# A change to a kernel

A Trainium2 kernel in raw Bass. Each change is traced through the code before it is run; then its result is given, and at the end why.

## The inputs

From the reference program:

~~~python
kernel_name = 'mk_conv_seq_d2_conv_nhwc512_r2_66afb5'
~~~

The reference program's inputs, by name, type and shape:

~~~text
x: float32 [2, 32, 32, 256]
L0_conv_gamma: float32 [256]
L0_conv_beta: float32 [256]
L0_conv_wq: float32 [256, 256]
L0_conv_bq: float32 [256]
L0_conv_wk: float32 [256, 256]
L0_conv_bk: float32 [256]
L0_conv_wv: float32 [256, 256]
L0_conv_bv: float32 [256]
L0_conv_wp: float32 [256, 256]
L0_conv_bp: float32 [256]
L1_conv_gn_gamma: float32 [256]
L1_conv_gn_beta: float32 [256]
L1_conv_wq: float32 [256, 256]
L1_conv_bq: float32 [256]
L1_conv_wk: float32 [256, 256]
L1_conv_bk: float32 [256]
L1_conv_wv: float32 [256, 256]
L1_conv_bv: float32 [256]
L1_conv_wo: float32 [256, 256]
L1_conv_bo: float32 [256]
~~~

## The kernel

This version passes the check below. Parts that the changes do not touch are left out, as marked.

~~~python
from contextlib import ExitStack
import concourse.bass as bass
from concourse import mybir
F32 = mybir.dt.float32
F32R = mybir.dt.float32r
ALU = mybir.AluOpType
ACT = mybir.ActivationFunctionType
AX_X = mybir.AxisListType.X
P = 128
GROUPS = 32
EPS = (1e-5, 1e-6)
BANK = 512
VECTORS = ("gamma", "beta", "bv", "bq", "bk", "bp")
WIDE = VECTORS[3:]
def two_attention_layers(nc, x, layers, vectors, out):
    IMAGES, N, C = x.shape
    LAYERS = len(layers)
    UNITS = IMAGES * LAYERS
    KC = C // P
    NB = N // P
    HALVES = N // BANK
    CHUNKS = UNITS * HALVES
    QB = BANK // P
    SQ = 32
    BLOCKS = BANK // SQ
    QUARTERS = P // SQ
    PER_GROUP = C // GROUPS
    WX = C + 2
    VX = 2 * C + 2
    SCALE = C ** -0.5
    NV = len(VECTORS)
    NR = NB // 2
    TQ = KC * HALVES
    RING = 6
    TILES = 12
    P_TILES = 16
    assert C == 256 and N == 1024 and IMAGES == 2 and LAYERS == 2
    x_rows = x.rearrange("b (k p) c -> b p k c", k=NB)
    vectors_of_layer = vectors.rearrange("(a l v) c -> a l v c", a=1, v=NV)
    out_rows = out.rearrange("b (k p) c -> b p k c", k=NB)
    def tile_of(c, kb):
        return (c * NB + kb) % TILES
    def exp_of(c, kb):
        return (c * NB + kb) % P_TILES
    ring_order = [("t", 0, h, k) for h in range(HALVES) for k in range(KC)]
# ... lines 46 to 50 left out
    for u in range(1, UNITS):
# ... lines 52 to 55 left out
        ring_order += [("O", 2 * u - 1, j) for j in range(2, QB)]
        ring_order += [("S", 2 * u + 1, kb) for kb in range(NB)]
        if u < UNITS - 1:
            ring_order += [("O", 2 * u, j) for j in range(2)]
            ring_order += [("t", u + 1, 0, k) for k in range(KC)]
            ring_order += [("O", 2 * u, j) for j in range(2, QB)]
        else:
            ring_order += [("O", 2 * u, j) for j in range(QB)]
    ring_order += [("O", CHUNKS - 1, j) for j in range(QB)]
    ring_place = {tile: n for n, tile in enumerate(ring_order)}
    with ExitStack() as ctx:
        def sb(name, shape, dt=F32, stack=ctx):
            return stack.enter_context(nc.sbuf_tensor(name, shape, dt))
        def ps(name):
            return ctx.enter_context(nc.psum_tensor(name, [P, BANK], F32))
        def sem(name):
            return ctx.enter_context(nc.semaphore(name))
        ident = sb("ident", [P, P])
        group_mean = sb("group_mean", [P, P])
        minus_half = sb("minus_half", [P, KC])
        xnat = sb("xnat", [P, IMAGES, NB, C])
# ... lines 77 to 82 left out
        att = sb("att", [P, LAYERS, NATT])
        eps = sb("eps", [P, LAYERS])
        out_bias = sb("out_bias", [P, LAYERS, C])
        xraw = sb("xraw", [P, KC, N])
        xn_hi = sb("xn_hi", [P, KC, N], F32R)
        xn_lo = sb("xn_lo", [P, KC, N], F32R)
        t_hi = sb("t_hi", [P, KC, N], F32R)
        t_lo = sb("t_lo", [P, KC, N], F32R)
        V = [sb(f"V{i}", [P, NB, VX], F32R) for i in range(2)]
        w_row = sb("w_row", [P, NB])
        R = sb("R", [P, BANK])
# ... lines 94 to 98 left out
        S = sb("S", [P, TILES, BANK])
# ... lines 100 to 125 left out
        ring = [ps(f"ring{i}") for i in range(RING)]
        X = ps("X")
        Z = ps("Z")
        def bank_of(*tile):
            return ring[ring_place[tile] % RING]
        ld_x = [[sem(f"ld_x{b}_{r}") for r in range(NR)] for b in range(IMAGES)]
        ld_w = {(l, k): sem(f"ld_{k}{l}") for l in range(LAYERS) for k in ("wq", "wk", "wv", "wp")}
        ld_vec = sem("ld_vec")
        ld_wide = [sem(f"ld_wide{l}") for l in range(LAYERS)]
        stored = sem("stored")
        po_const = sem("po_const")
# ... lines 137 to 145 left out
        pe_xT = sem("pe_xT")
# ... lines 147 to 155 left out
        ac_xT = sem("ac_xT")
# ... lines 157 to 166 left out
        dv_Wx = sem("dv_Wx")
        dv_ob = sem("dv_ob")
        dv_att = sem("dv_att")
        dv_bn = sem("dv_bn")
        dv_stat = sem("dv_stat")
        dv_xn = sem("dv_xn")
        dv_xl = sem("dv_xl")
# ... lines 174 to 182 left out
        dv_O = sem("dv_O")
        AGGR, DEV, DEV2, VARC, VARE, R0SQ, RERR, RSTD, GAIN, GMUL, SHIFT = range(1, 12)
        STAT = SHIFT
        def count_R(c, kb):
            return c * (NB - 1) + kb
        block = ctx.enter_context(nc.Block())
        @block.sync
        def _(sp):
            def load_image(b):
                for r in range(NR):
                    sp.dma_start(xnat[:, b, 2 * r:2 * r + 2, :], x_rows[b, :, 2 * r:2 * r + 2, :]
                                 ).then_inc(ld_x[b][r], 16)
            def load_weights(l, names):
                for name in names:
                    sp.dma_start(w_raw[l, name][:], layers[l][name].rearrange("(k p) d -> p k d", p=P)
                                 ).then_inc(ld_w[l, name], 16)
            def load_wide(l):
                at = VECTORS.index(WIDE[0])
                sp.dma_start(wide[:, l], vectors_of_layer[:, l, at:at + len(WIDE), :].to_broadcast([P, len(WIDE), C])
                             ).then_inc(ld_wide[l], 16)
            load_weights(0, ("wq", "wk"))
            load_image(0)
            load_weights(0, ("wv", "wp"))
            load_weights(1, ("wq", "wk"))
            load_wide(0)
            load_weights(1, ("wv", "wp"))
            load_wide(1)
            load_image(1)
            for u in range(UNITS - IMAGES, UNITS):
                for i in range(NB):
                    sp.wait_ge(dv_O, u * NB + i + 1)
                    sp.dma_start(out_rows[u % IMAGES, :, i, :], xnat[:, u % IMAGES, i, :]).then_inc(stored, 16)
            sp.wait_ge(stored, 16 * IMAGES * NB)
        @block.gpsimd
        def _(pool):
            nc.gpsimd.memset(ident[:], 1.0).then_inc(po_const, 1)
            nc.gpsimd.memset(group_mean[:], 1.0 / PER_GROUP).then_inc(po_const, 1)
            pool.wait_ge(po_const, 2)
            nc.gpsimd.affine_select(out=ident[:], in_=ident[:], compare_op=ALU.is_equal, fill=0.0, base=0,
                                    pattern=[[-1, P]], channel_multiplier=1).then_inc(po_const, 1)
            gv = group_mean[:, :].rearrange("p (g j) -> p g j", j=PER_GROUP)
            nc.gpsimd.affine_select(out=gv, in_=gv, compare_op=ALU.is_ge, fill=0.0, base=0,
                                    pattern=[[-PER_GROUP, P // PER_GROUP], [0, PER_GROUP]],
                                    channel_multiplier=1).then_inc(po_const, 1)
            pool.wait_ge(po_const, 4)
            nc.gpsimd.affine_select(out=gv, in_=gv, compare_op=ALU.is_ge, fill=0.0, base=PER_GROUP - 1,
                                    pattern=[[PER_GROUP, P // PER_GROUP], [0, PER_GROUP]],
                                    channel_multiplier=-1).then_inc(po_const, 1)
            def power(v):
                pool.wait_ge(dv_stat, v * STAT + VARE)
                nc.gpsimd.tensor_tensor(r0[:], var_e[:], minus_half[:], ALU.pow).then_inc(po_r0, 1)
            def residual(u, i):
                pool.wait_ge(pe_xT, u * NR + i // 2 + 1)
                rows = xnat[:, u % IMAGES, i, :]
                nc.gpsimd.tensor_tensor(rows, rows, out_bias[:, u // IMAGES, :], ALU.add).then_inc(po_resid, 1)
            def p_low(c, kb):
                pool.wait_ge(ac_P, c * NB + kb + 1)
                nc.gpsimd.tensor_tensor(P_lo[:, exp_of(c, kb), :], S[:, tile_of(c, kb), :],
                                        P_hi[:, exp_of(c, kb), :].bitcast(F32), ALU.subtract).then_inc(po_P, 1)
            pool.wait_ge(dv_const, 1)
            pool.wait_ge(dv_vec, 1)
            for l in range(LAYERS):
                nc.gpsimd.tensor_copy(wkT_bk[:, l, :, C], vec_cols[:, :, l * NV + VECTORS.index("bk")]
                                      ).then_inc(po_bk, 1)
            power(0)
            pool.wait_ge(dv_ob, 1)
            for u in range(UNITS):
                for i in range(NB):
                    residual(u, i)
                if u == 0:
                    power(1)
                for kb in range(NB):
                    p_low(2 * u, kb)
                if 0 < u < UNITS - 1:
                    power(u + 1)
                for kb in range(NB):
                    p_low(2 * u + 1, kb)
        @block.scalar
        def _(act):
            act.dma_start(vec_rows[:], vectors).then_inc(ld_vec, 16)
            def raw_rows(v, r, bank):
                act.wait_ge(pe_xT, v * NR + r + 1)
                if v:
                    act.wait_ge(dv_xl, v * TQ)
                nc.scalar.copy(xraw[:, :, 2 * r * P:2 * (r + 1) * P], bank[:, :].rearrange("p (k n) -> p k n", k=KC)
                               ).then_inc(ac_xT, 1)
            def weight_transposed(l, n):
                bank, dst = ((ring[4], wqT[:, l]), (ring[5], wkT_bk[:, l, :, 0:C]), (X, wvT[:, l]))[n]
                act.wait_ge(pe_wT, 3 * l + n + 1)
                nc.scalar.copy(dst, bank[:, :].rearrange("p (k c) -> p k c", k=KC)).then_inc(ac_wT, 1)
            def A_high(l, k):
                bank = ring[4 * l + k]
                act.wait_ge(pe_A, KC * l + k + 1)
                nc.scalar.activation(A_hi[:, l, k, :], bank[:, 0:C], ACT.Identity, scale=SCALE)
                nc.scalar.activation(Wx_hi[:, l, k, C:C + 1], bank[:, C:C + 1], ACT.Identity, scale=SCALE
                                     ).then_inc(ac_A, 1)
            def Wx_high(l, k):
                bank = ring[2 + k][:, 0:C] if l == 0 else X[:, k * C:(k + 1) * C]
                act.wait_ge(pe_Wx, KC * l + (k + 1 if l == 0 else KC))
                nc.scalar.copy(Wx_hi[:, l, k, 0:C], bank).then_inc(ac_Wx, 1)
            def normalise(v, q):
                h, k = divmod(q, KC)
                act.wait_ge(dv_stat, v * STAT + SHIFT)
                cols = slice(h * BANK, (h + 1) * BANK)
                nc.scalar.activation(xraw[:, k, cols], xraw[:, k, cols], ACT.Identity, bias=shift[:, k:k + 1],
                                     scale=gain[:, k:k + 1]).then_inc(ac_xn, 1)
            def xn_high(v, q):
                h, k = divmod(q, KC)
                if v:
                    act.wait_ge(pe_S, v * 2 * NB)
                if v == 1:
                    act.wait_ge(ac_xn, q + 1)
                else:
                    act.wait_ge(dv_xn, (v - (v > 1)) * TQ + q + 1)
                cols = slice(h * BANK, (h + 1) * BANK)
                nc.scalar.copy(xn_hi[:, k, cols], xraw[:, k, cols]).then_inc(ac_xh, 1)
            weight_transposed(0, 0)
            weight_transposed(0, 1)
            for r in range(NR):
                raw_rows(0, r, ring[2 + r % 2])
                if r == 1:
                    A_high(0, 0)
            A_high(0, 1)
# ... lines 306 to 316 left out
            xn_high(0, 3)
            def t_high(u, h, k):
                act.wait_ge(pe_t, u * TQ + h * KC + k + 1)
                nc.scalar.activation(t_hi[:, k, h * BANK:(h + 1) * BANK], bank_of("t", u, h, k)[:], ACT.Identity,
                                     bias=att[:, u // IMAGES, U0 + k:U0 + k + 1]).then_inc(ac_t, 1)
            def v_high(u, m):
                if u >= 2:
                    act.wait_ge(pe_O, 2 * (u - 1) * QB)
                act.wait_ge(pe_V, u * NB + m + 1)
                nc.scalar.copy(V[u % 2][:, m, 0:C], bank_of("V", u, m)[:, 0:C]).then_inc(ac_V, 1)
            def score_copy(c, kb):
                if c * NB + kb >= TILES:
                    act.wait_ge(po_P, c * NB + kb - TILES + 1)
                act.wait_ge(pe_S, c * NB + kb + 1)
                nc.scalar.copy(S[:, tile_of(c, kb), :], bank_of("S", c, kb)[:]).then_inc(ac_S, 1)
            def exponentials(c, kb):
                if c > 1:
                    act.wait_ge(pe_O, (c - 1) * QB)
                act.wait_ge(dv_D, c * NB + kb + 1)
                tile = tile_of(c, kb)
                nc.scalar.activation(P_hi[:, exp_of(c, kb), :], S[:, tile, :], ACT.Exp)
                nc.scalar.activation(S[:, tile, :], S[:, tile, :], ACT.Exp).then_inc(ac_P, 1)
# ... lines 339 to 342 left out
                Wx_high(1, k)
            for kb in range(NB):
                score_copy(0, kb)
                if kb < NR:
                    raw_rows(1, kb, Z)
            for m in range(NB):
                v_high(0, m)
            for kb in range(NB):
# ... lines 351 to 366 left out
            for u in range(1, UNITS):
# ... lines 368 to 372 left out
                        exponentials(before, 6 + m // 3)
                for kb in range(NB):
                    score_copy(first, kb)
                    if more and kb in (3, 6):
                        raw_rows(u + 1, kb // 3 - 1, Z)
                for kb in range(NB):
                    if kb in (3, 4):
                        t_high(u, 1, kb - 3)
                    if more and kb == 6:
                        raw_rows(u + 1, 2, Z)
                    exponentials(first, kb)
                for kb in range(NB):
                    score_copy(second, kb)
                    if kb == 0 and more:
                        raw_rows(u + 1, 3, Z)
                if more:
                    for q in range(TQ):
                        xn_high(u + 1, q)
                for kb in range(6):
                    if more and kb in (2, 3):
                        t_high(u + 1, 0, kb - 2)
                    exponentials(second, kb)
            for kb in range(6, NB):
                exponentials(CHUNKS - 1, kb)
        @block.vector
        def _(dve):
# ... lines 399 to 406 left out
            last.then_inc(dv_const, 1)
            dve.wait_ge(dv_const, 1)
            def statistics_of(v, r):
                dve.wait_ge(ac_xT, v * NR + r + 1)
                for k in range(KC):
                    last = nc.vector.bn_stats(bn[:, k, r, :], xraw[:, k, 2 * r * P:2 * (r + 1) * P])
                last.then_inc(dv_bn, 1)
            def A_low(l, k):
                bank = ring[4 * l + k]
                dve.wait_ge(ac_A, KC * l + k + 1)
                nc.vector.scalar_tensor_tensor(A_lo[:, l, k, :], bank[:, 0:C], SCALE,
                                               A_hi[:, l, k, :].bitcast(F32), ALU.mult, ALU.subtract)
                nc.vector.scalar_tensor_tensor(Wx_lo[:, l, k, C:C + 1], bank[:, C:C + 1], SCALE,
                                               Wx_hi[:, l, k, C:C + 1].bitcast(F32), ALU.mult, ALU.subtract
                                               ).then_inc(dv_A, 1)
            def Wx_low(l, k):
                bank = ring[2 + k][:, 0:C] if l == 0 else X[:, k * C:(k + 1) * C]
                dve.wait_ge(ac_Wx, KC * l + (k + 1 if l == 0 else KC))
                nc.vector.tensor_tensor(Wx_lo[:, l, k, 0:C], bank, Wx_hi[:, l, k, 0:C].bitcast(F32), ALU.subtract
                                        ).then_inc(dv_Wx, 1)
            def attention_vector(l, n):
                bq, bk = (wide[:, l, WIDE.index(name), :] for name in ("bq", "bk"))
                dve.wait_ge(ld_wide[l], 16)
                nc.vector.tensor_tensor_reduce(out=products[:, l, n, :], in0=w_raw[l, "wk"][:, n, :] if n < KC else bk,
                                               in1=bq, scale=SCALE, scalar=0.0, op0=ALU.mult, op1=ALU.add,
                                               accum_out=att[:, l, n:n + 1]).then_inc(dv_att, 1)
            def output_bias(l):
                dve.wait_ge(ld_wide[l], 16)
                dve.wait_ge(pe_ob, LAYERS)
                nc.vector.tensor_tensor(out_bias[:, l, :], Z[:, l * C:(l + 1) * C], wide[:, l, WIDE.index("bp"), :],
                                        ALU.add).then_inc(dv_ob, 1)
            def channel_statistics(v):
                dve.wait_ge(dv_bn, v * NR + NR)
                for k in range(KC):
                    last = nc.vector.bn_aggr(mv[:, k, :], bn[:, k, :, :].rearrange("p b s -> p (b s)"))
                last.then_inc(dv_stat, 1)
            def group_deviation(v):
                at = v * STAT
                dve.wait_ge(pe_gm, v + 1)
                nc.vector.tensor_copy(gmean[:], Z[:, 0:KC])
                dve.wait_ge(dv_stat, at + AGGR)
                nc.vector.tensor_tensor(dev[:], mv[:, :, 0], Z[:, 0:KC], ALU.subtract).then_inc(dv_stat, 1)
                dve.wait_ge(dv_stat, at + DEV)
                nc.vector.tensor_tensor(dev2[:], dev[:], dev[:], ALU.mult).then_inc(dv_stat, 1)
                dve.wait_ge(dv_stat, at + DEV2)
                nc.vector.tensor_tensor(var_c[:], dev2[:], mv[:, :, 1], ALU.add).then_inc(dv_stat, 1)
            def variance(v):
                dve.wait_ge(pe_gv, v + 1)
                nc.vector.tensor_scalar(var_e[:], Z[:, 0:KC], eps[:, v // IMAGES:v // IMAGES + 1], None, ALU.add
                                        ).then_inc(dv_stat, 1)
            def affine_map(v):
                at = v * STAT
                gamma, beta = (vec_cols[:, :, (v // IMAGES) * NV + n] for n in range(2))
                dve.wait_ge(po_r0, v + 1)
                nc.vector.tensor_tensor(r0sq[:], r0[:], r0[:], ALU.mult).then_inc(dv_stat, 1)
                dve.wait_ge(dv_stat, at + R0SQ)
                nc.vector.scalar_tensor_tensor(r_err[:], r0sq[:], -0.5, var_e[:], ALU.mult, ALU.mult
                                               ).then_inc(dv_stat, 1)
                dve.wait_ge(dv_stat, at + RERR)
                nc.vector.scalar_tensor_tensor(rstd[:], r_err[:], 1.5, r0[:], ALU.add, ALU.mult).then_inc(dv_stat, 1)
                dve.wait_ge(dv_stat, at + RSTD)
                nc.vector.tensor_tensor(gain[:], rstd[:], gamma, ALU.mult).then_inc(dv_stat, 1)
                dve.wait_ge(dv_stat, at + GAIN)
                nc.vector.tensor_tensor(gain_mean[:], gain[:], gmean[:], ALU.mult).then_inc(dv_stat, 1)
                dve.wait_ge(dv_stat, at + GMUL)
                nc.vector.tensor_tensor(shift[:], beta, gain_mean[:], ALU.subtract).then_inc(dv_stat, 1)
            def normalise(v, quarters=range(TQ)):
                dve.wait_ge(dv_stat, v * STAT + SHIFT)
                for q in quarters:
                    h, k = divmod(q, KC)
                    cols = slice(h * BANK, (h + 1) * BANK)
                    nc.vector.tensor_scalar(xraw[:, k, cols], xraw[:, k, cols], gain[:, k:k + 1], shift[:, k:k + 1],
                                            ALU.mult, ALU.add).then_inc(dv_xn, 1)
            def xn_low(v, q):
                h, k = divmod(q, KC)
                cols = slice(h * BANK, (h + 1) * BANK)
                dve.wait_ge(ac_xh, v * TQ + q + 1)
                nc.vector.tensor_tensor(xn_lo[:, k, cols], xraw[:, k, cols], xn_hi[:, k, cols].bitcast(F32),
                                        ALU.subtract).then_inc(dv_xl, 1)
# ... lines 486 to 506 left out
            def t_low(u, h, k):
                dve.wait_ge(ac_t, u * TQ + h * KC + k + 1)
                cols = slice(h * BANK, (h + 1) * BANK)
                nc.vector.scalar_tensor_tensor(t_lo[:, k, cols], bank_of("t", u, h, k)[:],
                                               att[:, u // IMAGES, U0 + k:U0 + k + 1],
                                               t_hi[:, k, cols].bitcast(F32), ALU.add, ALU.subtract).then_inc(dv_t, 1)
            def v_low(u, m):
                bank = bank_of("V", u, m)
                dve.wait_ge(ac_V, u * NB + m + 1)
                nc.vector.tensor_tensor(V[u % 2][:, m, C + 2:VX], bank[:, 0:C], V[u % 2][:, m, 0:C].bitcast(F32),
                                        ALU.subtract)
                nc.vector.tensor_scalar(w_row[:, m:m + 1], bank[:, C:C + 1], att[:, u // IMAGES, D0:D0 + 1], None,
                                        ALU.add).then_inc(dv_V, 1)
            def running_max(c, kb):
                dve.wait_ge(ac_S, c * NB + kb + 1)
                if kb > 1:
                    dve.wait_ge(dv_R, count_R(c, kb - 1))
                earlier = R[:] if kb > 1 else S[:, tile_of(c, 0), :]
                nc.vector.tensor_tensor(R[:], bank_of("S", c, kb)[:], earlier, ALU.max).then_inc(dv_R, 1)
            def values_of_queries(c):
                dve.wait_ge(dv_V, c // 2 * NB + (c % 2 + 1) * QB)
                of_group = w_query[:, c % 2, :].rearrange("p (j g) -> p g j", g=QUARTERS)
                for g in range(QUARTERS):
                    last = nc.vector.tensor_copy(of_group[:, g, :],
                                                 w_row[g * SQ:(g + 1) * SQ, (c % 2) * QB:(c % 2 + 1) * QB])
                last.then_inc(dv_w, 1)
            def query_maxima(c):
                dve.wait_ge(dv_R, count_R(c, NB - 1))
                nc.vector.transpose(X[:], R[:]).then_inc(dv_turned, 1)
                dve.wait_ge(dv_turned, c + 1)
                nc.vector.tensor_reduce(quarters[:, 0, :], X[:, :].rearrange("p (b n) -> p b n", n=SQ), AX_X, ALU.max,
                                        negate=True).then_inc(dv_max, 1)
                dve.wait_ge(dv_max, 3 * c + 1)
                for g in range(1, QUARTERS):
                    last = nc.vector.tensor_copy(quarters[0:SQ, g, :], quarters[g * SQ:(g + 1) * SQ, 0, :])
                last.then_inc(dv_max, 1)
                dve.wait_ge(dv_max, 3 * c + 2)
                nc.vector.tensor_reduce(neg_max[:], quarters[0:SQ, :, :].rearrange("p g b -> p b g"), AX_X, ALU.min
                                        ).then_inc(dv_max, 1)
            def query_shift(c):
                w = w_query[:, c % 2, :]
                dve.wait_ge(dv_w, c + 1)
                dve.wait_ge(dv_max, 3 * c + 3)
                nc.vector.tensor_tensor(neg_less[:], neg_max[:], w, ALU.subtract).then_inc(dv_shift, 1)
                dve.wait_ge(dv_shift, 3 * c + 1)
                for g in range(QUARTERS):
                    last = nc.vector.tensor_tensor(neg_shift[g * SQ:(g + 1) * SQ, :], neg_less[:], w, ALU.add)
                last.then_inc(dv_shift, 1)
                dve.wait_ge(dv_shift, 3 * c + 2)
                nc.vector.transpose(X[:], neg_shift[:, :, None].to_broadcast([P, BLOCKS, SQ])).then_inc(dv_shift, 1)
            def shifted(c, kb):
                dve.wait_ge(dv_shift, 3 * c + 3)
                tile = S[:, tile_of(c, kb), :]
                nc.vector.tensor_tensor(tile, X[:], tile, ALU.add).then_inc(dv_D, 1)
            def output(c, j):
                n, bank = c * QB + j, bank_of("O", c, j)
                inv = row_inv[:, n % 2:n % 2 + 1]
                dve.wait_ge(pe_O, n + 1)
                nc.vector.reciprocal(inv, bank[:, C:C + 1]).then_inc(dv_inv, 1)
                dve.wait_ge(po_resid, n + 1)
                dve.wait_ge(dv_inv, n + 1)
                rows = xnat[:, (c // 2) % IMAGES, (c % 2) * QB + j, :]
                nc.vector.scalar_tensor_tensor(rows, bank[:, 0:C], inv, rows, ALU.mult, ALU.add).then_inc(dv_O, 1)
            for k in range(KC):
                t_low(0, 0, k)
# ... lines 572 to 581 left out
                attention_vector(1, n)
            for kb in range(1, NB):
                running_max(0, kb)
                if kb <= NR:
                    statistics_of(1, kb - 1)
                if kb == NR:
                    channel_statistics(1)
            query_maxima(0)
            for m in range(QB):
                v_low(0, m)
# ... lines 592 to 596 left out
            v_low(0, 6)
            v_low(0, 7)
            values_of_queries(1)
            group_deviation(1)
            shifted(0, 1)
            for kb in range(1, NB):
                running_max(1, kb)
                if kb < NB - 1:
                    shifted(0, kb + 1)
                if kb == 3:
                    variance(1)
                if kb == 4:
                    affine_map(1)
            query_maxima(1)
            query_shift(1)
            for kb in range(2):
# ... lines 613 to 625 left out
            for u in range(1, UNITS):
# ... lines 627 to 633 left out
                    values_of_queries(c)
                for kb in range(1, NB):
                    running_max(first, kb)
                    if more and kb in (3, 6):
                        statistics_of(u + 1, kb // 3 - 1)
                query_maxima(first)
                query_shift(first)
# ... lines 641 to 648 left out
                shifted(first, 6)
                shifted(first, 7)
                output(before, 2)
                if more:
                    statistics_of(u + 1, 2)
                output(before, 3)
                if more:
                    statistics_of(u + 1, 3)
                    channel_statistics(u + 1)
                running_max(second, 1)
                running_max(second, 2)
                if more:
                    group_deviation(u + 1)
                running_max(second, 3)
                if more:
                    variance(u + 1)
                running_max(second, 4)
                if more:
                    affine_map(u + 1)
                running_max(second, 5)
                if more:
                    normalise(u + 1, range(1))
                running_max(second, 6)
                if more:
                    normalise(u + 1, range(1, 2))
                running_max(second, 7)
                if more:
                    normalise(u + 1, range(2, TQ))
                query_maxima(second)
                query_shift(second)
                output(first, 0)
                if more:
                    xn_low(u + 1, 0)
                    xn_low(u + 1, 1)
                shifted(second, 0)
                shifted(second, 1)
# ... lines 685 to 688 left out
                if more:
                    xn_low(u + 1, 2)
                    xn_low(u + 1, 3)
                    shifted(second, 2)
                    t_low(u + 1, 0, 0)
                    shifted(second, 3)
                    t_low(u + 1, 0, 1)
                    output(first, 2)
                    shifted(second, 4)
                    shifted(second, 5)
                    output(first, 3)
                else:
                    for kb in range(4, NB):
                        shifted(second, kb)
# ... lines 703 to 707 left out
        def _(pe):
# ... lines 709 to 720 left out
            def A_product(l, mc):
                bank = ring[4 * l + mc]
                pe.wait_ge(ac_wT, 3 * l + 2)
                pe.wait_ge(po_bk, l + 1)
                for kd in range(KC):
                    last = nc.tensor.matmul(bank[:, 0:C + 1], wqT[:, l, kd, mc * P:(mc + 1) * P],
                                            wkT_bk[:, l, kd, :], start=(kd == 0), stop=(kd == KC - 1))
                last.then_inc(pe_A, 1)
            def Wx_product(l, mc):
                pe.wait_ge(ac_wT, 3 * l + 3)
                pe.wait_ge(ld_w[l, "wp"], 16)
                bank = ring[2 + mc][:, 0:C] if l == 0 else X[:, mc * C:(mc + 1) * C]
                for kd in range(KC):
                    last = nc.tensor.matmul(bank, wvT[:, l, kd, mc * P:(mc + 1) * P],
                                            w_raw[l, "wp"][:, kd, :], start=(kd == 0), stop=(kd == KC - 1))
                last.then_inc(pe_Wx, 1)
            def output_bias(l):
                pe.wait_ge(ld_w[l, "wp"], 16)
                r = l * NV + VECTORS.index("bv")
                for kd in range(KC):
                    last = nc.tensor.matmul(Z[:, l * C:(l + 1) * C], vec_cols[:, kd, r:r + 1].to_broadcast([P, P]),
                                            w_raw[l, "wp"][:, kd, :], start=(kd == 0), stop=(kd == KC - 1))
                last.then_inc(pe_ob, 1)
            def transpose_rows(bank, v, r):
                for k in range(KC):
                    for i in range(2):
                        last = nc.tensor.transpose(bank[:, (2 * k + i) * P:(2 * k + i + 1) * P],
                                                   xnat[:, v % IMAGES, 2 * r + i, k * P:(k + 1) * P], ident[:])
                last.then_inc(pe_xT, 1)
            def mean_of_groups(v):
                pe.wait_ge(ac_xT, v * NR + NR)
                pe.wait_ge(dv_stat, v * STAT + AGGR)
                nc.tensor.matmul(Z[:, 0:KC], group_mean[:], mv[:, :, 0], start=True, stop=True).then_inc(pe_gm, 1)
            def variance_of_groups(v):
                pe.wait_ge(dv_stat, v * STAT + VARC)
                nc.tensor.matmul(Z[:, 0:KC], group_mean[:], var_c[:], start=True, stop=True).then_inc(pe_gv, 1)
            def keep_running(n):
                for _ in range(n):
                    nc.tensor.matmul(Z[:, 0:P], R[:, 0:P], R[:, 0:P], start=True, stop=True)
# ... lines 760 to 769 left out
            for r in range(NR):
                pe.wait_ge(ld_x[0][r], 16)
                if r >= 2:
                    pe.wait_ge(ac_xT, r - 1)
                transpose_rows(ring[2 + r % 2], 0, r)
                if r == 1:
                    A_product(0, 0)
            A_product(0, 1)
# ... lines 778 to 783 left out
            transpose_weight(1, 1)
            pe.wait_ge(dv_stat, VARE)
            output_bias(0)
            for mc in range(KC):
                A_product(1, mc)
            transpose_weight(1, 2)
            def wait_for_bank(*tile):
                n = ring_place[tile] - RING
                if n < 0:
                    if tile[0] == "S":
                        pe.wait_ge(dv_A, LAYERS * KC)
                    return
                kind, *at = ring_order[n]
# ... lines 797 to 806 left out
            def t_product(u, h, k):
                l = u // IMAGES
                if k == 0:
                    pe.wait_ge(dv_xl, u * TQ + (h + 1) * KC)
                if u == 0:
                    if h == 0:
                        pe.wait_ge(dv_A, KC)
                    else:
                        pe.wait_ge(dv_Wx, KC)
                wait_for_bank("t", u, h, k)
                bank = bank_of("t", u, h, k)
                cols = slice(h * BANK, (h + 1) * BANK)
                mine = slice(k * P, (k + 1) * P)
                for kc in range(KC):
                    nc.tensor.matmul(bank[:], A_lo[:, l, kc, mine], xn_hi[:, kc, cols], start=(kc == 0), stop=False)
                    nc.tensor.matmul(bank[:], A_hi[:, l, kc, mine], xn_lo[:, kc, cols], start=False, stop=False)
                    last = nc.tensor.matmul(bank[:], A_hi[:, l, kc, mine], xn_hi[:, kc, cols],
                                            start=False, stop=(kc == KC - 1))
                last.then_inc(pe_t, 1)
            def values(u, m):
                l = u // IMAGES
                wait_for_bank("V", u, m)
                pe.wait_ge(dv_xl, u * TQ + (m // QB + 1) * KC)
                bank = bank_of("V", u, m)[:, 0:WX]
                rows = slice(m * P, (m + 1) * P)
                for kc in range(KC):
                    nc.tensor.matmul(bank, xn_lo[:, kc, rows], Wx_hi[:, l, kc, :], start=(kc == 0), stop=False)
                    nc.tensor.matmul(bank, xn_hi[:, kc, rows], Wx_lo[:, l, kc, :], start=False, stop=False)
                    last = nc.tensor.matmul(bank, xn_hi[:, kc, rows], Wx_hi[:, l, kc, :],
                                            start=False, stop=(kc == KC - 1))
                last.then_inc(pe_V, 1)
            def scores(c, kb):
                u, h = divmod(c, 2)
                pe.wait_ge(dv_t, u * TQ + (h + 1) * KC)
                wait_for_bank("S", c, kb)
                bank = bank_of("S", c, kb)
                keys = slice(kb * P, (kb + 1) * P)
                cols = slice(h * BANK, (h + 1) * BANK)
                for kc in range(KC):
                    nc.tensor.matmul(bank[:], xn_lo[:, kc, keys], t_hi[:, kc, cols], start=(kc == 0), stop=False)
                    nc.tensor.matmul(bank[:], xn_hi[:, kc, keys], t_lo[:, kc, cols], start=False, stop=False)
                    last = nc.tensor.matmul(bank[:], xn_hi[:, kc, keys], t_hi[:, kc, cols],
                                            start=False, stop=(kc == KC - 1))
                last.then_inc(pe_S, 1)
            def next_rows(v, r):
                if r == 0:
                    pe.wait_ge(dv_stat, (v - 1) * STAT + VARE)
                    pe.wait_ge(dv_ob, LAYERS)
                else:
                    pe.wait_ge(ac_xT, v * NR + r)
                if v < IMAGES:
                    pe.wait_ge(ld_x[v][r], 16)
                else:
                    pe.wait_ge(dv_O, (v - IMAGES) * NB + 2 * r + 2)
                transpose_rows(Z, v, r)
            def attend(c, j, kb):
                v, tile, mine = V[(c // 2) % 2], exp_of(c, kb), slice(j * P, (j + 1) * P)
                bank = bank_of("O", c, j)
                nc.tensor.matmul(bank[:, 0:C + 2], P_hi[:, tile, mine], v[:, kb, 0:C + 2], start=(kb == 0), stop=False)
                nc.tensor.matmul(bank[:, 0:C], P_hi[:, tile, mine], v[:, kb, C + 2:VX], start=False, stop=False)
                last = nc.tensor.matmul(bank[:, 0:C + 2], P_lo[:, tile, mine], v[:, kb, 0:C + 2],
                                        start=False, stop=(kb == NB - 1))
                if kb == NB - 1:
                    last.then_inc(pe_O, 1)
            def attention(c, before_third, before_last):
                pe.wait_ge(po_P, (c + 1) * NB)
                for j in range(QB):
                    wait_for_bank("O", c, j)
                    for kb in range(NB):
                        attend(c, j, kb)
                    if j == 1:
                        before_third()
                    if j == 2:
                        before_last()
            def attention_by_keys(c, kb):
                pe.wait_ge(po_P, c * NB + kb + 1)
                for j in range(QB):
                    if kb == 0:
                        wait_for_bank("O", c, j)
                    attend(c, j, kb)
# ... lines 887 to 892 left out
                Wx_product(1, mc)
            for kb in range(NB):
                scores(0, kb)
                if kb < NR:
                    next_rows(1, kb)
                if kb == 6:
                    mean_of_groups(1)
            for m in range(NB):
                values(0, m)
            for kb in range(NB):
                scores(1, kb)
                if kb == 4:
                    variance_of_groups(1)
            for kb in range(NB):
                attention_by_keys(0, kb)
            for k in range(KC):
                t_product(1, 0, k)
            for u in range(1, UNITS):
                before, first, second = 2 * u - 1, 2 * u, 2 * u + 1
                more = u < UNITS - 1
                def second_half():
                    for k in range(KC):
                        t_product(u, 1, k)
                def third_rows():
                    if more:
                        next_rows(u + 1, 2)
                def next_first_half():
                    if more:
                        for k in range(KC):
                            t_product(u + 1, 0, k)
                for m in range(NB):
                    values(u, m)
                for kb in range(NB):
                    scores(first, kb)
                    if more and kb in (2, 5):
                        next_rows(u + 1, kb // 3)
                attention(before, second_half, third_rows)
                for kb in range(NB):
                    scores(second, kb)
                    if kb == 0 and more:
                        next_rows(u + 1, 3)
                    if more and kb == 2:
                        mean_of_groups(u + 1)
                    if more and kb == 4:
                        variance_of_groups(u + 1)
                attention(first, next_first_half, lambda: None)
            for kb in range(NB // 2):
                attention_by_keys(CHUNKS - 1, kb)
            pe.wait_ge(po_P, CHUNKS * NB)
# ... lines 942 to 949 left out
def kernel(**inputs):
# ... lines 951 to 956 left out
    def dram(name, a):
        a = _np.ascontiguousarray(a)
        arrays[f"in_{name}"] = a
        return nc.dram_tensor(f"in_{name}", a.shape, _mybir.dt.from_np(a.dtype), kind="ExternalInput").ap()
# ... lines 961 to 963 left out
    out = nc.dram_tensor("out_0", inputs["x"].shape, _mybir.dt.float32, kind="ExternalOutput").ap()
# ... lines 965 to 969 left out
~~~

## The check

Each version is built for the chip and then run in the instruction-level simulator with its race detector on. The run must end, and the outputs must be finite and agree with the reference within bounds. A version can fail by a data race, a semaphore race, a deadlock, NaN or inf, wrong values, a read of memory that it has not written, or a refusal by the build. The simulator fills memory that was never written with NaN and refuses most reads of bytes that still belong to an earlier tile.

## Change 1, to the kernel above

~~~diff
--- before.py
+++ after.py
@@ -33,6 +33,7 @@
     TQ = KC * HALVES
     RING = 6
     TILES = 12
+    MOVED = 16 * QUARTERS ** 2
     P_TILES = 16
     assert C == 256 and N == 1024 and IMAGES == 2 and LAYERS == 2
     x_rows = x.rearrange("b (k p) c -> b p k c", k=NB)
@@ -56,9 +57,9 @@
         ring_order += [("O", 2 * u - 1, j) for j in range(2, QB)]
         ring_order += [("S", 2 * u + 1, kb) for kb in range(NB)]
         if u < UNITS - 1:
-            ring_order += [("O", 2 * u, j) for j in range(2)]
+            ring_order += [("O", 2 * u, j) for j in range(3)]
             ring_order += [("t", u + 1, 0, k) for k in range(KC)]
-            ring_order += [("O", 2 * u, j) for j in range(2, QB)]
+            ring_order += [("O", 2 * u, j) for j in range(3, QB)]
         else:
             ring_order += [("O", 2 * u, j) for j in range(QB)]
     ring_order += [("O", CHUNKS - 1, j) for j in range(QB)]
@@ -83,6 +84,7 @@
         att = sb("att", [P, LAYERS, NATT])
         eps = sb("eps", [P, LAYERS])
         out_bias = sb("out_bias", [P, LAYERS, C])
+        moved = sb("moved", [P, KC, NB, QUARTERS, SQ])
         xraw = sb("xraw", [P, KC, N])
         xn_hi = sb("xn_hi", [P, KC, N], F32R)
         xn_lo = sb("xn_lo", [P, KC, N], F32R)
@@ -130,6 +132,7 @@
             return ring[ring_place[tile] % RING]
         ld_x = [[sem(f"ld_x{b}_{r}") for r in range(NR)] for b in range(IMAGES)]
         ld_w = {(l, k): sem(f"ld_{k}{l}") for l in range(LAYERS) for k in ("wq", "wk", "wv", "wp")}
+        mv_x = {(v, i): sem(f"mv_x{v}_{i}") for v in range(1, UNITS) for i in range(NB)}
         ld_vec = sem("ld_vec")
         ld_wide = [sem(f"ld_wide{l}") for l in range(LAYERS)]
         stored = sem("stored")
@@ -167,6 +170,7 @@
         dv_Wx = sem("dv_Wx")
         dv_ob = sem("dv_ob")
         dv_att = sem("dv_att")
+        dv_turn = sem("dv_turn")
         dv_bn = sem("dv_bn")
         dv_stat = sem("dv_stat")
         dv_xn = sem("dv_xn")
@@ -208,6 +212,20 @@
             load_weights(1, ("wv", "wp"))
             load_wide(1)
             load_image(1)
+            def move_rows(v, i):
+                if v < IMAGES:
+                    sp.wait_ge(ld_x[v][i // 2], 16)
+                else:
+                    sp.wait_ge(dv_O, (v - IMAGES) * NB + i + 1)
+                if v > 1:
+                    sp.wait_ge(dv_turn, (v - 2) * NR + i // 2 + 1)
+                for g in range(QUARTERS):
+                    rows = xnat[g * SQ:(g + 1) * SQ, v % IMAGES, i, :].rearrange("p (k a c) -> p a k c", k=KC, c=SQ)
+                    for a in range(QUARTERS):
+                        sp.dma_start(moved[a * SQ:(a + 1) * SQ, :, i, g, :], rows[:, a]).then_inc(mv_x[v, i], 16)
+            for v in range(1, UNITS):
+                for i in range(NB):
+                    move_rows(v, i)
             for u in range(UNITS - IMAGES, UNITS):
                 for i in range(NB):
                     sp.wait_ge(dv_O, u * NB + i + 1)
@@ -232,7 +250,10 @@
                 pool.wait_ge(dv_stat, v * STAT + VARE)
                 nc.gpsimd.tensor_tensor(r0[:], var_e[:], minus_half[:], ALU.pow).then_inc(po_r0, 1)
             def residual(u, i):
-                pool.wait_ge(pe_xT, u * NR + i // 2 + 1)
+                if u == 0:
+                    pool.wait_ge(pe_xT, i // 2 + 1)
+                else:
+                    pool.wait_ge(mv_x[u, i], MOVED)
                 rows = xnat[:, u % IMAGES, i, :]
                 nc.gpsimd.tensor_tensor(rows, rows, out_bias[:, u // IMAGES, :], ALU.add).then_inc(po_resid, 1)
             def p_low(c, kb):
@@ -260,10 +281,8 @@
         @block.scalar
         def _(act):
             act.dma_start(vec_rows[:], vectors).then_inc(ld_vec, 16)
-            def raw_rows(v, r, bank):
-                act.wait_ge(pe_xT, v * NR + r + 1)
-                if v:
-                    act.wait_ge(dv_xl, v * TQ)
+            def raw_rows(r, bank):
+                act.wait_ge(pe_xT, r + 1)
                 nc.scalar.copy(xraw[:, :, 2 * r * P:2 * (r + 1) * P], bank[:, :].rearrange("p (k n) -> p k n", k=KC)
                                ).then_inc(ac_xT, 1)
             def weight_transposed(l, n):
@@ -299,7 +318,7 @@
             weight_transposed(0, 0)
             weight_transposed(0, 1)
             for r in range(NR):
-                raw_rows(0, r, ring[2 + r % 2])
+                raw_rows(r, ring[2 + r % 2])
                 if r == 1:
                     A_high(0, 0)
             A_high(0, 1)
@@ -343,8 +362,6 @@
                 Wx_high(1, k)
             for kb in range(NB):
                 score_copy(0, kb)
-                if kb < NR:
-                    raw_rows(1, kb, Z)
             for m in range(NB):
                 v_high(0, m)
             for kb in range(NB):
@@ -373,24 +390,18 @@
                         exponentials(before, 6 + m // 3)
                 for kb in range(NB):
                     score_copy(first, kb)
-                    if more and kb in (3, 6):
-                        raw_rows(u + 1, kb // 3 - 1, Z)
                 for kb in range(NB):
                     if kb in (3, 4):
                         t_high(u, 1, kb - 3)
-                    if more and kb == 6:
-                        raw_rows(u + 1, 2, Z)
                     exponentials(first, kb)
                 for kb in range(NB):
                     score_copy(second, kb)
-                    if kb == 0 and more:
-                        raw_rows(u + 1, 3, Z)
                 if more:
                     for q in range(TQ):
                         xn_high(u + 1, q)
                 for kb in range(6):
-                    if more and kb in (2, 3):
-                        t_high(u + 1, 0, kb - 2)
+                    if more and kb in (3, 4):
+                        t_high(u + 1, 0, kb - 3)
                     exponentials(second, kb)
             for kb in range(6, NB):
                 exponentials(CHUNKS - 1, kb)
@@ -407,7 +418,15 @@
             last.then_inc(dv_const, 1)
             dve.wait_ge(dv_const, 1)
             def statistics_of(v, r):
-                dve.wait_ge(ac_xT, v * NR + r + 1)
+                if v == 0:
+                    dve.wait_ge(ac_xT, r + 1)
+                else:
+                    for i in (2 * r, 2 * r + 1):
+                        dve.wait_ge(mv_x[v, i], MOVED)
+                    nc.vector.transpose(xraw[:, :, 2 * r * P:2 * (r + 1) * P],
+                                        moved[:, :, 2 * r:2 * r + 2].rearrange("p k i g c -> p k (i g c)")
+                                        ).then_inc(dv_turn, 1)
+                    dve.wait_ge(dv_turn, (v - 1) * NR + r + 1)
                 for k in range(KC):
                     last = nc.vector.bn_stats(bn[:, k, r, :], xraw[:, k, 2 * r * P:2 * (r + 1) * P])
                 last.then_inc(dv_bn, 1)
@@ -582,10 +601,8 @@
                 attention_vector(1, n)
             for kb in range(1, NB):
                 running_max(0, kb)
-                if kb <= NR:
-                    statistics_of(1, kb - 1)
-                if kb == NR:
-                    channel_statistics(1)
+                if kb in (3, 5, 7):
+                    statistics_of(1, kb // 2 - 1)
             query_maxima(0)
             for m in range(QB):
                 v_low(0, m)
@@ -597,15 +614,18 @@
             v_low(0, 6)
             v_low(0, 7)
             values_of_queries(1)
-            group_deviation(1)
+            statistics_of(1, 3)
+            channel_statistics(1)
             shifted(0, 1)
             for kb in range(1, NB):
                 running_max(1, kb)
                 if kb < NB - 1:
                     shifted(0, kb + 1)
-                if kb == 3:
+                if kb == 2:
+                    group_deviation(1)
+                if kb == 4:
                     variance(1)
-                if kb == 4:
+                if kb == 5:
                     affine_map(1)
             query_maxima(1)
             query_shift(1)
@@ -634,7 +654,7 @@
                     values_of_queries(c)
                 for kb in range(1, NB):
                     running_max(first, kb)
-                    if more and kb in (3, 6):
+                    if more and kb in (4, 7):
                         statistics_of(u + 1, kb // 3 - 1)
                 query_maxima(first)
                 query_shift(first)
@@ -649,35 +669,28 @@
                 shifted(first, 6)
                 shifted(first, 7)
                 output(before, 2)
+                output(before, 3)
+                running_max(second, 1)
                 if more:
                     statistics_of(u + 1, 2)
-                output(before, 3)
+                for kb in range(2, 5):
+                    running_max(second, kb)
                 if more:
                     statistics_of(u + 1, 3)
                     channel_statistics(u + 1)
-                running_max(second, 1)
-                running_max(second, 2)
+                running_max(second, 5)
+                running_max(second, 6)
                 if more:
                     group_deviation(u + 1)
-                running_max(second, 3)
+                running_max(second, 7)
+                query_maxima(second)
                 if more:
                     variance(u + 1)
-                running_max(second, 4)
-                if more:
-                    affine_map(u + 1)
-                running_max(second, 5)
-                if more:
-                    normalise(u + 1, range(1))
-                running_max(second, 6)
-                if more:
-                    normalise(u + 1, range(1, 2))
-                running_max(second, 7)
-                if more:
-                    normalise(u + 1, range(2, TQ))
-                query_maxima(second)
                 query_shift(second)
                 output(first, 0)
                 if more:
+                    affine_map(u + 1)
+                    normalise(u + 1)
                     xn_low(u + 1, 0)
                     xn_low(u + 1, 1)
                 shifted(second, 0)
@@ -690,13 +703,13 @@
                     xn_low(u + 1, 2)
                     xn_low(u + 1, 3)
                     shifted(second, 2)
+                    output(first, 2)
+                    shifted(second, 3)
                     t_low(u + 1, 0, 0)
-                    shifted(second, 3)
+                    shifted(second, 4)
                     t_low(u + 1, 0, 1)
-                    output(first, 2)
-                    shifted(second, 4)
+                    output(first, 3)
                     shifted(second, 5)
-                    output(first, 3)
                 else:
                     for kb in range(4, NB):
                         shifted(second, kb)
@@ -741,14 +754,15 @@
                     last = nc.tensor.matmul(Z[:, l * C:(l + 1) * C], vec_cols[:, kd, r:r + 1].to_broadcast([P, P]),
                                             w_raw[l, "wp"][:, kd, :], start=(kd == 0), stop=(kd == KC - 1))
                 last.then_inc(pe_ob, 1)
-            def transpose_rows(bank, v, r):
+            def transpose_rows(bank, r):
                 for k in range(KC):
                     for i in range(2):
                         last = nc.tensor.transpose(bank[:, (2 * k + i) * P:(2 * k + i + 1) * P],
-                                                   xnat[:, v % IMAGES, 2 * r + i, k * P:(k + 1) * P], ident[:])
+                                                   xnat[:, 0, 2 * r + i, k * P:(k + 1) * P], ident[:])
                 last.then_inc(pe_xT, 1)
             def mean_of_groups(v):
-                pe.wait_ge(ac_xT, v * NR + NR)
+                if v == 0:
+                    pe.wait_ge(ac_xT, NR)
                 pe.wait_ge(dv_stat, v * STAT + AGGR)
                 nc.tensor.matmul(Z[:, 0:KC], group_mean[:], mv[:, :, 0], start=True, stop=True).then_inc(pe_gm, 1)
             def variance_of_groups(v):
@@ -771,7 +785,7 @@
                 pe.wait_ge(ld_x[0][r], 16)
                 if r >= 2:
                     pe.wait_ge(ac_xT, r - 1)
-                transpose_rows(ring[2 + r % 2], 0, r)
+                transpose_rows(ring[2 + r % 2], r)
                 if r == 1:
                     A_product(0, 0)
             A_product(0, 1)
@@ -848,17 +862,6 @@
                     last = nc.tensor.matmul(bank[:], xn_hi[:, kc, keys], t_hi[:, kc, cols],
                                             start=False, stop=(kc == KC - 1))
                 last.then_inc(pe_S, 1)
-            def next_rows(v, r):
-                if r == 0:
-                    pe.wait_ge(dv_stat, (v - 1) * STAT + VARE)
-                    pe.wait_ge(dv_ob, LAYERS)
-                else:
-                    pe.wait_ge(ac_xT, v * NR + r)
-                if v < IMAGES:
-                    pe.wait_ge(ld_x[v][r], 16)
-                else:
-                    pe.wait_ge(dv_O, (v - IMAGES) * NB + 2 * r + 2)
-                transpose_rows(Z, v, r)
             def attend(c, j, kb):
                 v, tile, mine = V[(c // 2) % 2], exp_of(c, kb), slice(j * P, (j + 1) * P)
                 bank = bank_of("O", c, j)
@@ -893,15 +896,13 @@
                 Wx_product(1, mc)
             for kb in range(NB):
                 scores(0, kb)
-                if kb < NR:
-                    next_rows(1, kb)
-                if kb == 6:
-                    mean_of_groups(1)
             for m in range(NB):
                 values(0, m)
             for kb in range(NB):
                 scores(1, kb)
-                if kb == 4:
+                if kb == 2:
+                    mean_of_groups(1)
+                if kb == 5:
                     variance_of_groups(1)
             for kb in range(NB):
                 attention_by_keys(0, kb)
@@ -913,9 +914,6 @@
                 def second_half():
                     for k in range(KC):
                         t_product(u, 1, k)
-                def third_rows():
-                    if more:
-                        next_rows(u + 1, 2)
                 def next_first_half():
                     if more:
                         for k in range(KC):
@@ -924,18 +922,14 @@
                     values(u, m)
                 for kb in range(NB):
                     scores(first, kb)
-                    if more and kb in (2, 5):
-                        next_rows(u + 1, kb // 3)
-                attention(before, second_half, third_rows)
+                attention(before, second_half, lambda: None)
                 for kb in range(NB):
                     scores(second, kb)
-                    if kb == 0 and more:
-                        next_rows(u + 1, 3)
-                    if more and kb == 2:
+                    if more and kb == 6:
                         mean_of_groups(u + 1)
-                    if more and kb == 4:
+                    if more and kb == 7:
                         variance_of_groups(u + 1)
-                attention(first, next_first_half, lambda: None)
+                attention(first, lambda: None, next_first_half)
             for kb in range(NB // 2):
                 attention_by_keys(CHUNKS - 1, kb)
             pe.wait_ge(po_P, CHUNKS * NB)
~~~

### Trace

1. Hunks in order.
 - MOVED = 256. Ring order: three O(2u) tiles, then t(u+1,0,·), then the last O.
 - New SBUF `moved` [128,2,8,4,32], semaphores mv_x (24) and dv_turn.
 - SP: `move_rows`, 16 DMAs per (v,i), placed between the loads and the stores.
 - Pool: `residual` waits on mv_x for u>0. Nothing else on Pool changes.
 - ACT: `raw_rows` only for image 0; the later calls are removed; t_high(u+1,0,·) moves one trip later.
 - DVE: `statistics_of` transposes `moved` into xraw for v>0. Statistics steps move: variance(1) goes from kb==3 to kb==4, affine_map(1) from 4 to 5, group_deviation(1) to kb==2. In the u loop they also move later, and the output/t_low order changes.
 - PE: `next_rows` is removed; mean_of_groups(1) follows scores(1,2) and variance_of_groups(1) follows scores(1,5); next_first_half is called after j==2.

2. Counts and layout of the move. QUARTERS is 128/32 = 4, so MOVED = 16·16 = 256. Each (v,i) issues 4·4 DMAs of +16, which is 256. Only the full sum satisfies the wait, which fits the rule that just the full count means the data landed. Source `rows[:, a]` is [32,2,32] and the destination `moved[a*SQ:(a+1)*SQ, :, i, g, :]` is [32,2,32]. Partition slices stay in dim 0 on both sides. Thus moved[32a+p,k,i,g,c] = xnat[32g+p,i,128k+32a+c]. The 32×32 block transpose gives xraw[32a+c,k,128i+32g+p], which is channel by token, as the old PE path gave. Input [128,2,256] equals output [128,2,256] for r=0, 1 and 3. Layout is right.

3. Reuse of `moved`. For v=2, i=0 SP waits dv_turn ≥ 1, which is transpose (1,0). For v=3, i=7 it waits 4+3+1 = 8, transpose (2,3). The reads end before the bytes are overwritten.

4. Reads of xnat. For v=1 SP waits `ld_x[v][i // 2]`; for v=2, i=5 it waits dv_O ≥ 6, and output n=5 is row 5 of image 0. The residual that rewrites the row waits on `mv_x[u, i]`. Read and write are ordered.

5. xraw after the removed `act.wait_ge(dv_xl, v * TQ)`. The writer is now DVE, whose earlier xn_low(v-1,·) waited on ac_xh, so ACT has finished reading. The transpose is followed by a wait on dv_turn before bn_stats. In the printed u loop xn_low(u,·) precedes statistics_of(u+1,·). For v=0 the xn_low calls are among omitted lines. No fault is shown.

6. Ring order against PE. PE issues O0, O1, O2, then t0, t1, then O3, by `if j == 2: before_last()`. This matches the new order. The body of wait_for_bank is partly left out; no conflict is visible.

7. Space. `moved` adds 2·8·128·4 = 8192 bytes per partition. Some allocations take another stack and several are left out, so the total cannot be formed.

8. The statistics steps of v=1 now come later, so who waits for variance(1)? Pool is printed in full. For u=0 it runs residual(0,·), then `power(1)`, then p_low(0,kb). power(1) does `pool.wait_ge(dv_stat, v * STAT + VARE)` with STAT=11, VARE=5: dv_stat ≥ 16. So no p_low increments po_P until variance(1) has run.

9. DVE around it:
 - `running_max(1, kb)` runs for kb=1,2,3,4.
 - After kb=4 comes `if kb == 4: variance(1)`.
 - running_max(1,4) first waits `ac_S` ≥ 8+4+1 = 13.

10. Who gives the 13th ac_S? Its printed producer is score_copy: trips (0,0..7) give 8, (1,0..3) give 12, (1,4) gives 13. The calls for c=1 lie in omitted lines, but the body of score_copy is printed: `if c * NB + kb >= TILES: act.wait_ge(po_P, c * NB + kb - TILES + 1)`. For (1,4), 12 ≥ 12, so it waits po_P ≥ 1.

11. po_P ≥ 1 comes from p_low(0,0), which is behind power(1) on Pool. The cycle is DVE running_max(1,4) → ACT score_copy(1,4) → Pool p_low(0,0) → Pool power(1) → DVE variance(1), which sits behind running_max(1,4) on the same queue. Could variance(1) or another dv_stat increment run earlier? The increments for v=1 are AGGR at 12, DEV, DEV2, VARC at 15, then VARE at 16. Only variance(1) supplies 16, since affine_map(1) is later still. Nothing breaks the cycle.

12. Cross-check with the old code: variance(1) came after running_max(1,3), needing ac_S ≥ 12. score_copy(1,3) has index 11 < 12 and takes no po_P wait, so the old order had exactly enough tiles. The move by one trip crosses TILES = 12.

13. PE makes it worse: variance_of_groups(1) now follows scores(1,5), and variance(1) waits `pe_gv` ≥ 2. Even with PE running ahead, the cycle of step 11 remains.

14. Later u: power(u+1) sits after p_low(2u,·) and before p_low(2u+1,·). Copies for c=2u+1 wait po_P up to 16u+15-12+1 = 16u+4, within the p_low(2u) range that ends at 16u+8. variance(u+1) after running_max(second,7) is therefore reachable. For u=1, statistics_of(2,3) needs dv_O ≥ 8, given by output(1,3) before it. Only the v=1 placement is at fault.

15. Weighing: the transfers, layout and reuse are closed by their waits. The cycle across DVE, ACT and Pool is certain on every schedule and is met in the first unit, before any output. The forecast is a deadlock, with variance(1) never reached. A refusal for space is the remaining alternative.

Verdict before the run: it deadlocks (chance of passing: 3 in 100).

### Result

The version deadlocked.

~~~text
DeadlockException: Deadlock detected!
simulate(): machine quiescent with 17 timeline(s) still parked — deadlock:
  core 0 I-1608: parked on SemWait { wait: SyncWait { sync_type: semaphore, id: 169, ant_name: Some("ac_S"), wait_mode: sem_ge_imm, wait_value: Some(13), wait_reg: None }, receive_overhead_ns: 11 }
  core 0 I-207: parked on SemWait { wait: SyncWait { sync_type: semaphore, id: 192, ant_name: Some("dv_O"), wait_mode: sem_ge_imm, wait_value: Some(1), wait_reg: None }, receive_overhead_ns: 0 }
  core 0 I-2769: parked on SemWait { wait: SyncWait { sync_type: semaphore, id: 148, ant_name: Some("po_P"), wait_mode: sem_ge_imm, wait_value: Some(1), wait_reg: None }, receive_overhead_ns: 12 }
  core 0 I-560: parked on SemWait { wait: SyncWait { sync_type: semaphore, id: 180, ant_name: Some("dv_stat"), wait_mode: sem_ge_imm, wait_value: Some(16), wait_reg: None }, receive_overhead_ns: 35 }
[cut]
~~~

## Trying a fix

Step 11 found it: I-1608's `ac_S` 13 is running_max(1,4), and `dv_stat` 16 is power(1). Here variance(1) goes before running_max(1,4); affine_map(1) follows it back, since left-out normalise(1) calls on ACT may need it before score_copy(1,5).

~~~diff
--- before.py
+++ after.py
@@ -624,7 +624,7 @@
                 if kb == 2:
                     group_deviation(1)
+                if kb == 3:
+                    variance(1)
                 if kb == 4:
-                    variance(1)
-                if kb == 5:
                     affine_map(1)
             query_maxima(1)
~~~

With TILES = 12, running_max(1,3) needs no po_P, so variance(1) can raise dv_stat to 16 and release power(1). It now waits for pe_gv after scores(1,5), whose bank likely comes from V(0,7), already freed by v_low(0,7). group_deviation(1) at kb 2 still supplies VARC. The remaining risk is a race or a value fault in the new move path, hidden so far by the deadlock; its printed waits appear closed. Chance of passing: 86 in 100.

The patched version passed the check.

The patched version passed, so returning the two calls is enough to end the deadlock; it was not run on a chip. It cures the fault and adds no wait. It gives up the later places for `variance(1)` and `affine_map(1)`, a small part of the change. Moving `affine_map(1)` back rests on a guess about left-out ACT lines, and no run tested it alone. Another place that might be mended is Pool, with `power(1)` behind `p_low(0, 0)`; it too depends on left-out lines of ACT.

## Why change 1 failed

The rule comes from the code: each queue runs in program order, and a `wait_ge` blocks everything behind it. The first copies fill fresh tiles of `S`; a later copy needs a release by `p_low`, which stands behind `power(1)` on Pool. The old kernel had the same Pool order, but there `variance(1)` followed a maximum that needs only copies into fresh tiles.

A chip would hang too, since the same semaphore waits can never be met; the Trainium skill's page on debugging hangs lists unsatisfiable waits as a cause.

The trace in hindsight. The decisive steps are 8 to 11; step 12 adds why the old order just fitted. The bound of step 14, 16u+4 against 16u+8, holds on a recount. The one claim not borne out is "PE makes it worse" in step 13: PE is not on the cycle, and the patched version keeps `variance_of_groups(1)` behind `scores(1, 5)`. Step 10 inferred the calls of `score_copy` for c=1, which are left out; the message supports it. Steps 5, 6 and 7 left the v=0 `xn_low` calls, `wait_for_bank` and the space total open. Step 5 also says that the printed u loop puts `xn_low(u, ·)` before `statistics_of(u + 1, ·)`; for u=1 the print does not show it, since the `xn_low(1, ·)` calls are left out. The deadlock did not settle the later-unit checks, but the patched version keeps the moved rows, the ring order and the `moved` buffer, and it passed. The trace named no second fault, and the runs showed none.

To carry over. When a step that another queue awaits is moved to a later trip of a loop over a ring of tiles, compute the first trip whose copy must reuse a tile. Then check whether the release of that tile stands behind a wait for the moved step, on its own queue or through other queues.
